# A change to a kernel

A Trainium2 kernel in raw Bass. Each change is traced through the code before it is run; then its result is given, and at the end why.

## The kernel

This version passes the check below. Parts that the changes do not touch are left out, as marked.

~~~python
from contextlib import ExitStack
import numpy as np
import concourse.bass as bass
from concourse import mybir
ALU = mybir.AluOpType
ACT = mybir.ActivationFunctionType
F32 = mybir.dt.float32
F32R = mybir.dt.float32r
I32 = mybir.dt.int32
AX_X = mybir.AxisListType.X
P = 128
B, S, D = 8, 256, 256
KT = D // P
HALVES = S // P
T = B * HALVES
KV, H, HD = 77, 16, 16
HT = H // KT
# ... lines 18 to 21 left out
HG = HT // ROW_TILES
KC = KV * HG
VW = P + HT
# ... lines 25 to 39 left out
HC = CAP // 2
EPS = 1e-5
PIECE = 512
Q, K, V, O = range(4)
def flamingo_program(nc, x, ctx_t, attn_w, rows, cols, gates, router_w, w_first, w_second, xe, ye, v_d, out):
    with ExitStack() as scope:
        def sem(name):
            return scope.enter_context(nc.semaphore(name))
        def psum(name, shape):
            return scope.enter_context(nc.psum_tensor(name, shape, F32))
        place = [nc.sbuf_base + (-nc.sbuf_base) % 64]
        def sb(name, shape, dt=F32):
            size = int(np.prod(shape[1:])) * 4
            t = nc.alloc_sbuf_tensor_at(name, shape, dt, offset=place[0])
            place[0] += size + (-size) % 64
            return t
        xe = nc.dram_tensor("slot_rows", [XE_ROWS, ROW], F32, kind="Internal").ap()
        xs = sb("residual", [P, T, D])
        act_hi = sb("act_hi", [P, KT, B * S], F32R)
        act_lo = sb("act_lo", [P, KT, B * S], F32R)
# ... lines 60 to 64 left out
        before = sb("before", [P, P])
        ones = sb("ones", [P, P])
        earlier = sb("earlier", [P, 2, E1, T])
        head_mask = sb("head_mask", [P, HT])
        pair_mask = sb("pair_mask", [P, HG])
# ... lines 70 to 76 stand in the diff
        rw = sb("rw", [P, KT, 8])
        warm = sb("warm", [P, 1])
        order_w = sb("order_w", [P, E1])
# ... lines 80 to 82 left out
        phase = place[0]
        prob = [sb(f"prob{u}", [P, PT * P]) for u in range(4)]
        v_blk = sb("v_blk", [P, KT * PT, VW])
        ctx_all = sb("ctx_all", [P, KT, B * KV])
        first_ffn_end = max(place[0], phase + 4 * PIECE * 4 + 2 * M0 * S * 4)
        place[0] = first_ffn_end
        xn = sb("xn", [P, HALVES, D])
        xn_t = sb("xn_t", [P, KT, S])
# ... lines 91 to 96 left out
        place[0] = phase
# ... lines 98 to 104 left out
        place[0] = first_ffn_end
# ... lines 106 to 109 left out
        place[0] = first_hid
# ... lines 111 to 115 left out
        place[0] = late = max(place[0], end_attention)
        xn2 = sb("xn2", [P, HALVES, D])
        stage = sb("stage", [P, KT, S])
        o_t = sb("o_t", [P, KT, S])
# ... lines 120 to 127 left out
        mv2 = sb("mv2", [P, HALVES, 2])
        rstd2 = sb("rstd2", [P, HALVES])
        wa = sb("wa", [P, KT, 4, D])
        end_late = place[0]
# ... lines 132 to 142 stand in the diff
        den = sb("den", [P, T])
        gates12 = sb("gates12", [P, 2, T])
        pos = sb("pos", [P, 2 * T])
        first = sb("first", [P, 2 * T])
        keep = sb("keep", [P, 2 * T])
        slot = sb("slot", [P, 2 * T])
# ... lines 149 to 154 stand in the diff
        assert max(end_late, end_ffn) <= nc.sbuf_usable_end, (end_late, end_ffn, nc.sbuf_usable_end)
        def yg4(k, q):
# ... lines 157 to 161 left out
        bank = [psum(f"bank{i}", [P, 512]) for i in range(2)]
# ... lines 163 to 168 left out
        x_first, x_second, x_rest, small_in, rows_in, zero_out = (
            sem(n) for n in ("x_first", "x_second", "x_rest", "small_in", "rows_in", "zero_out"))
        wk_in, wv_in, wa_in, ctx_all_in = sem("wk_in"), sem("wv_in"), sem("wa_in"), [sem(f"ctx_all_in{i}") for i in range(2)]
        wq_in, k_first, kt_first = sem("wq_in"), sem("k_first"), sem("kt_first")
        v_out, v_pad = sem("v_out"), sem("v_pad")
        v_in = [sem(f"v_in{i}") for i in range(KT)]
        raw_in = [sem(f"raw_in{i}") for i in range(9)]
        consts, masked, zeros, v_zero, tanh_done = sem("consts"), sem("masked"), sem("zeros"), sem("v_zero"), sem("tanh_done")
        sel_done = sem("sel_done")
        bias_done = sem("bias_done")
        stats_done, mv_done, eps_done, rstd_done, xn_ready, xnt_psum, xnt_ready = (
            sem(n) for n in ("stats_done", "mv_done", "eps_done", "rstd_done", "xn_ready", "xnt_psum", "xnt_ready"))
# ... lines 181 to 187 stand in the diff
            sem(n) for n in ("s_psum", "max_done", "sub_done", "exp_done", "recip_done"))
        pt_psum, pt_ready, v_psum, v_ready, pv_psum, oq_ready, ot_psum, ot_ready, o_psum, x_new = (
            sem(n) for n in ("pt_psum", "pt_ready", "v_psum", "v_ready", "pv_psum", "oq_ready", "ot_psum", "ot_ready",
                             "o_psum", "x_new"))
        x_ffn, xb_done = sem("x_ffn"), sem("xb_done")
        hi13, lo13, hi2, lo2, lo2_first = sem("hi13"), sem("lo13"), sem("hi2"), sem("lo2"), sem("lo2_first")
        gu_psum, silu_done, gu_free, hid_hi_done, hid_ready, tail_zero = (
            sem(n) for n in ("gu_psum", "silu_done", "gu_free", "hid_hi_done", "hid_ready", "tail_zero"))
        gu0_psum, silu0_done, prod0_done, hid0_high, hid0_ready = (
            sem(n) for n in ("gu0_psum", "silu0_done", "prod0_done", "hid0_high", "hid0_ready"))
        y0_psum, y0_kept, y0_moved, y0_done, y0_first = (
            sem(n) for n in ("y0_psum", "y0_kept", "y0_moved", "y0_done", "y0_first"))
        ys_psum, ys_done = sem("ys_psum"), sem("ys_done")
        home_ready, home_kept, home_next = sem("home_ready"), sem("home_kept"), sem("home_next")
        xe_load, xet_psum, xe_hi_done, xe_ready = sem("xe_load"), sem("xet_psum"), sem("xe_hi_done"), sem("xe_ready")
        yr_psum, yr_copied, y_stored = sem("yr_psum"), sem("yr_copied"), sem("y_stored")
        choice, route, e_done, pos_psum = sem("choice"), sem("route"), sem("e_done"), sem("pos_psum")
        sums_psum, sums_kept, earlier_done = sem("sums_psum"), sem("sums_kept"), sem("earlier_done")
        puts_ready, slots_ready = sem("puts_ready"), sem("slots_ready")
        scattered, rows_kept = sem("scattered"), sem("rows_kept")
        gathered = [sem(f"gathered{i}") for i in range(4)]
        added, final, stored = sem("added"), sem("final"), sem("stored")
        def staged(layer, g):
            return g + 1 - layer
# ... lines 212 to 248 left out
        def _(sp):
# ... lines 250 to 259 left out
            def place_values(g, dt):
                v_g = v_d[bass.ds(g, 1), :, :].rearrange("a k n -> (a k) n")
                if not isinstance(g, int) or g > 0:
                    sp.wait_ge(pv_psum, KT * g - KT + 1 + dt)
# ... lines 264 to 307 left out
            def context(half):
                part = slice(half * (B // 2), (half + 1) * (B // 2))
                sp.dma_start(ctx_all[:, :, half * HALF_KEYS:(half + 1) * HALF_KEYS],
                             ctx_t[:, :, part, :].rearrange("k p b n -> p k (b n)")).then_inc(ctx_all_in[half], 16)
# ... lines 312 to 314 left out
            matrix(0, Q).then_inc(wq_in, 16)
            context(1)
# ... lines 317 to 325 stand in the diff
                sp.dma_start(raw[:, m, :], w_first[e, m]).then_inc(raw_in[m], 16)
            def down_load(e, j):
# ... lines 328 to 332 left out
            def place_outputs(e):
                part, i = divmod(e, P // C0)
                sp.wait_ge(y0_kept, 2 * e + 4)
                for j in range(P // C0):
                    sp.dma_start(yh[i * C0:(i + 1) * C0, HALVES * j + part::HALVES * (P // C0), 0:D],
# ... lines 338 to 417 left out
        def _(pe):
# ... lines 419 to 436 left out
            def norm2_t(g):
                pe.wait_ge(xn2_ready, g + 1)
                transpose4(bank[0], xn2).then_inc(xn2t_psum, 1)
            def route_logits(g, o):
                pe.wait_ge(stage_ready, staged(1, g))
                for h in range(HALVES):
                    for kt in range(KT):
                        last = nc.tensor.matmul(o[:, h * 8:h * 8 + 8], stage[:, kt, h * P:(h + 1) * P], rw[:, kt, :],
                                                start=kt == 0, stop=kt == KT - 1)
                last.then_inc(logit_psum, 1)
            def scores(g, par, u, first):
# ... lines 448 to 450 left out
                for hg in range(ROW_TILES):
                    rows = slice(hg * HG * HD, (hg + 1) * HG * HD)
# ... lines 453 to 463 left out
            def weighted_values(g, dt):
# ... lines 465 to 470 left out
                last.then_inc(pv_psum, 1)
            def out_transposes(g):
                pe.wait_ge(oq_ready, KT * g + KT)
                transpose4(bank[0], o_q).then_inc(ot_psum, 1)
# ... lines 475 to 481 left out
            def queries(g):
                pe.wait_ge(xnt_ready, g + 1)
# ... lines 484 to 488 left out
            def values(layer, i, o):
                for c, t in enumerate(V_GROUPS[layer][i]):
                    for kt in range(KT):
                        last = nc.tensor.matmul(o[0:v_tile_rows(t), c * D:(c + 1) * D], ctx_all[:, kt, t * P:t * P + v_tile_rows(t)],
                                                wa[:, kt, V, :], start=kt == 0, stop=kt == KT - 1)
                last.then_inc(v_psum, 1)
            def attention_step(layer, b, n, par):
                g = b + B * layer
                start = layer == 0 and n == 0
                some = n != 0
                two = n is None or n >= 2
                three = n is None or n >= 3
                final_step = n == B - 1
                pe.wait_ge(qt_ready, KT * g + KT)
# ... lines 503 to 522 stand in the diff
                    pe.wait_ge(wv_in, 16)
                    values(0, 0, bank[1])
                if two:
                    pe.wait_ge(ot_ready, g - 1)
                if not final_step:
# ... lines 528 to 533 left out
                if start:
                    pe.wait_ge(kt_ready, 1)
                if layer == 0 and n == 1:
# ... lines 537 to 553 stand in the diff
                    pe.wait_ge(v_ready, 2)
                    values(0, 2, bank[1])
# ... lines 556 to 561 stand in the diff
            def warm_array():
                pe.wait_ge(consts, 1)
                for _ in range(WARM):
                    nc.tensor.matmul(bank_p[0][:, 0:P], ones[:], ones[:], start=True, stop=True)
            def attention(layer):
# ... lines 567 to 592 left out
                pe.wait_ge(oq_ready, KT * g)
                weighted_values(g, 0)
                if layer == 1:
                    pe.wait_ge(sub_done, 4 * g + 4)
                    shared_weights(0)
                    pe.wait_ge(lo_ready, B + PIECE // S)
                    pe.wait_ge(hi_ready, B + PIECE // S)
# ... lines 600 to 607 left out
                pe.wait_ge(oq_ready, KT * g + 1)
                weighted_values(g, 1)
                if layer == 0:
                    pe.wait_ge(wk_in, 32)
                    keys(0, 0, key_bank(0, 0))
                    pe.wait_ge(stage_ready, staged(layer, g - 2))
                else:
# ... lines 615 to 617 left out
                    pe.wait_ge(logit_done, B - 2)
# ... lines 619 to 629 left out
                else:
# ... lines 631 to 633 left out
                    pe.wait_ge(logit_done, B - 1)
                pe.wait_ge(stage_ready, staged(layer, g - 1))
# ... lines 636 to 697 left out
            def last_down(j):
                if j == 0:
                    pe.wait_ge(yr_copied, YR_FREE + TT * E1)
                    pe.wait_ge(xe_ready, 4 * (E1 + 1))
# ... lines 702 to 719 left out
            def slots_t(e, hf):
                pe.wait_ge(xe_load, 32 * (e + 1))
                for kt in range(KT):
                    n = 4 * e + KT * hf + kt
                    if not isinstance(e, int) or n >= KT:
                        pe.wait_ge(xe_ready, n - KT + 1)
# ... lines 726 to 729 left out
            def expert(e):
                for hf in range(2):
                    pe.wait_ge(xe_ready, 4 * e + KT * hf + KT)
# ... lines 733 to 790 left out
        def _(act):
            def split13(slot_f, n_load, at, width=PIECE):
                act.wait_ge(raw_in[slot_f], 16 * n_load)
                nc.scalar.activation(w_hi[:, at, 0:width], raw[:, slot_f, 0:width], ACT.Copy).then_inc(hi13, 1)
            def split2(slot_j, n_load, at):
                act.wait_ge(raw_in[slot_j], 16 * n_load)
                nc.scalar.activation(w_hi[:, at, :], raw[:, slot_j, :], ACT.Copy).then_inc(hi2, 1)
            def first_keys(half):
                act.wait_ge((k_first, k_psum)[half], 1)
                for dt in range(KT):
                    src = (score[dt], bank_p[dt])[half]
                    last = nc.scalar.activation(k_t[:, dt, half * HALF_KEYS:(half + 1) * HALF_KEYS], src[:, 0:HALF_KEYS], ACT.Identity,
                                                bias=bias_cols[:, 0, 1, dt:dt + 1])
                last.then_inc((kt_first, kt_ready)[half], 1)
            def keys(layer):
# ... lines 806 to 808 left out
                for dt in range(KT):
                    last = nc.scalar.activation(k_t[:, dt, :].rearrange("p (h n) -> p h n", h=2),
                                                score[dt][:].rearrange("p (h n) -> p h n", h=2)[:, :, 0:w], ACT.Identity,
                                                bias=bias_cols[:, layer, 1, dt:dt + 1])
                last.then_inc(kt_ready, 1)
# ... lines 814 to 825 stand in the diff
            def queries(layer, g):
                act.wait_ge(q_psum, g + 1)
                for dt in range(KT):
                    nc.scalar.activation(q_t[:, bass.ds(g % 2, 1), dt, :].rearrange("p a s -> p (a s)"),
                                         bank[0][:, dt * S:(dt + 1) * S], ACT.Identity,
                                         bias=bias_cols[:, layer, 0, dt:dt + 1]).then_inc(qt_ready, 1)
            def exps(g, u):
                act.wait_ge(sub_done, 4 * g + u + 1)
                pv = prob[u][:, 0:SC]
                nc.scalar.activation(pv, pv, ACT.Exp).then_inc(exp_done, 1)
            def probs_t(g, u):
                dt, qt = divmod(u, 2)
                for grp, (j, n) in enumerate(((0, 3), (3, 2))):
                    act.wait_ge(pt_psum, 8 * g + 2 * u + grp + 1)
                    at = dt * PT + j
                    nc.scalar.activation(prob_t[:, at:at + n, qt * P:(qt + 1) * P],
                                         bank_p[grp][:, 0:n * P].rearrange("p (j n) -> p j n", j=n), ACT.Copy).then_inc(pt_ready, 1)
            def out_t(layer, g):
                act.wait_ge(ot_psum, g + 1)
                for dt in range(KT):
                    last = nc.scalar.activation(o_t[:, dt, :], bank[0][:, dt * S:(dt + 1) * S], ACT.Identity,
                                                bias=bias_cols[:, layer, 2, dt:dt + 1])
                last.then_inc(ot_ready, 1)
            def values(layer, i, src):
                act.wait_ge(v_psum, len(V_GROUPS[0]) * layer + i + 1)
                for c, t in enumerate(V_GROUPS[layer][i]):
                    last = nc.scalar.activation(v_rows[0:v_tile_rows(t), t, :], src[0:v_tile_rows(t), c * D:(c + 1) * D], ACT.Copy)
                last.then_inc(v_ready, 1)
            def attention_step(layer, b, n):
                g = b + B * layer
                some = n != 0
# ... lines 857 to 871 stand in the diff
                if not final_step:
                    norm_t(g + 1)
                if layer == 0 and n == 0:
                    values(0, 1, bank[1])
                if n == 0:
                    queries(layer, g + 1)
                    exps(g, 0)
# ... lines 879 to 885 stand in the diff
                    p = bass.ds(b - 2, 1)
                    nc.scalar.activation(w_hi[:, p, :], raw[:, p, :], ACT.Copy).then_inc(hi13, 1)
                if layer == 1 and n is None:
                    nc.scalar.activation(w_hi[:, bass.ds(b + (FT - 3), 1), :], raw[:, bass.ds(b - 3, 1), :], ACT.Copy).then_inc(hi2, 1)
                if some and not final_step:
                    queries(layer, g + 1)
                probs_t(g, 1)
                exps(g, 2)
                if final_step:
                    out_t(layer, g - 1)
                exps(g, 3)
# ... lines 897 to 900 left out
            def keep_rows(b, g):
                act.wait_ge(xn2_ready, g + 1)
                nc.scalar.activation(yh[:, bass.ds(b * HALVES, HALVES), 0:D], xn2[:], ACT.Copy).then_inc(rows_kept, 1)
            def attention(layer):
# ... lines 905 to 930 left out
                if layer == 1:
                    shared_silu(0, 0)
# ... lines 933 to 939 stand in the diff
                    shared_silu(0, 1)
# ... lines 941 to 947 stand in the diff
                    keys(1)
                    act.wait_ge(xn2t_psum, B)
                    nc.scalar.activation(act_hi[:, :, (B - 1) * S:], bank[0][:].rearrange("p (k s) -> p k s", k=KT), ACT.Copy).then_inc(hi_ready, 1)
                    values(1, 2, bank_p[1])
# ... lines 952 to 958 stand in the diff
                act.wait_ge(gu_free, n + 2)
                nc.scalar.activation(silu[0:rows_n, buf, 0:width], src, ACT.Silu).then_inc(silu_done, 1)
            def first_silu(e, m):
# ... lines 962 to 965 left out
                nc.scalar.activation(silu0[0:rows_n, m % 4, :], banks[m][0:rows_n, 0:S], ACT.Silu).then_inc(silu0_done, 1)
            def first_high(e, par, m):
                act.wait_ge(prod0_done, M0 * e + m + 5)
                up = banks[m][64:P, 0:S] if m == 0 else banks[m][:, S:2 * S]
                nc.scalar.activation(hid0_hi[par][0:64 if m == 0 else P, m, :], up, ACT.Copy).then_inc(hid0_high, 1)
            def first_layer(e, par, before_it):
                for m in range(M0):
# ... lines 973 to 978 left out
                    if m == 1 and before_it:
# ... lines 980 to 982 left out
                        nc.scalar.activation(y0_rows[:, 1 - par, 0, :], bank_p[0][:, 0:D], ACT.Identity,
                                             scale=tanh_gate[:, 2:3]).then_inc(y0_kept, 1)
# ... lines 985 to 996 left out
            def hidden_high(n, f, at, width):
                act.wait_ge(gu_free, n + 4)
                nc.scalar.activation(hid_hi[:, f, at:at + width], prod[:, f % 2, 0:width], ACT.Copy).then_inc(hid_hi_done, 1)
# ... lines 1000 to 1011 left out
            def expert(e):
                for hf in range(2):
                    for f in range(FT):
                        n = GU_ROUTED + 2 * FT * e + FT * hf + f
                        silu_of(n, f % 2, banks[2 + 2 * (f % 2)][:, 0:HC], P, HC)
                        if hf > 0 or f > 0:
                            g = (f - 1) % FT
                            hidden_high(n - 1, g, HC * (hf if f > 0 else 0), HC)
                        if hf == 0 and f < 4:
                            split2(f, piece2_slot_load(e + 1, f), FT + f)
                        if hf == 1:
                            split13(f, piece13_slot_load(e + 2, f), f)
                        if hf == 1 and f == FT // 2:
                            slots_hi(e + 1, 0)
# ... lines 1026 to 1034 stand in the diff
            act.dma_start(bias_cols[:], cols).then_inc(small_in, 16)
            act.wait_ge(small_in, 32)
            nc.scalar.activation(tanh_gate[:], gate[:], ACT.Tanh).then_inc(tanh_done, 1)
# ... lines 1038 to 1048 left out
            for f in range(3, FT):
                if f == FT - 1:
                    act.wait_ge(sums_psum, 1)
                    nc.scalar.activation(tile_sums[0:T * E1, :, :].rearrange("p c n -> p (c n)"), bank[1][0:T * E1, 0:2 * P],
                                         ACT.Copy).then_inc(sums_kept, 1)
# ... lines 1054 to 1064 left out
        def _(dve):
# ... lines 1066 to 1077 left out
            def xs_row(b, h):
                return xs[:, bass.ds(b * HALVES + h, 1), :].rearrange("p a d -> p (a d)")
            def norm_stats(layer, b, first):
# ... lines 1081 to 1087 left out
                if not first:
                    dve.wait_ge(xn_ready, g)
                carry(g)
                row_stats(lambda h: xs_row(b, h), stats, stats_done, mv, mv_done, g)
            def normalise(src, dst, m, r, r_sem, done, g):
                dve.wait_ge(r_sem, g + 1)
                for h in range(HALVES):
                    last = nc.vector.tensor_scalar(dst[:, h, :], src(h), m[:, h, 0:1], r[:, h:h + 1], ALU.subtract, ALU.mult)
                last.then_inc(done, 1)
            def norm(layer, b, first):
                g = b + B * layer
# ... lines 1099 to 1125 stand in the diff
                of = mx[:, u].rearrange("p (g h) -> p g h", g=ROW_TILES)
                nc.vector.tensor_reduce(of, score_tiles(u).rearrange("p g (n h) -> p g h n", h=HG), AX_X, ALU.max).then_inc(max_done, 1)
                dve.wait_ge(max_done, 4 * g + u + 1)
                if not start:
                    dve.wait_ge(pt_psum, 8 * g - 8 + 2 * u + 2)
                nc.vector.tensor_tensor(by_tile(prob[u]), score_tiles(u).rearrange("p g (n h) -> p g n h", h=HG),
                                        of.unsqueeze(2).to_broadcast([P, ROW_TILES, KV, HG]), ALU.subtract).then_inc(sub_done, 1)
            def normalise_out(g, dt):
                dve.wait_ge(pv_psum, KT * g + dt + 1)
# ... lines 1135 to 1140 stand in the diff
            def add_attention(layer, b, g, o):
                dve.wait_ge(o_psum, g + 1)
                dve.wait_ge(xb_done, g + 1)
                two = xs[:, bass.ds(b * HALVES, HALVES), :].rearrange("p a d -> p (a d)")
                nc.vector.scalar_tensor_tensor(out=two, in0=o[:, 0:HALVES * D], scalar=tanh_gate[:, layer:layer + 1], in1=two,
                                               op0=ALU.mult, op1=ALU.add).then_inc(x_new, 1)
            def norm2_stats(b, g, first):
                dve.wait_ge(x_new, g + 1)
                if not first:
                    dve.wait_ge(xn2_ready, g)
                carry(g)
                row_stats(lambda h: xs_row(b, h), stats2, stats2_done, mv2, mv2_done, g)
            def keep_logits(b, src):
                dve.wait_ge(logit_psum, b + 1)
                nc.vector.tensor_copy(logits[:, bass.ds(b * HALVES, HALVES), :],
                                      src[:, 0:HALVES * 8].rearrange("p (h e) -> p h e", h=HALVES)).then_inc(logit_done, 1)
            def scale_rows():
                dve.wait_ge(tanh_done, 1)
                dve.wait_ge(rows_in, 32)
# ... lines 1160 to 1166 stand in the diff
                some = n != 0
                two = n is None or n >= 2
                three = n is None or n >= 3
# ... lines 1170 to 1180 stand in the diff
                    norm_stats(layer, b + 2, False)
                if two:
                    add_attention(layer, b - 2, g - 2, bank[1])
# ... lines 1184 to 1199 stand in the diff
                nc.vector.tensor_reduce(head_sel[:], ident[:].rearrange("p (n h) -> p h n", h=HT), AX_X, ALU.add).then_inc(sel_done, 1)
                dve.wait_ge(sel_done, 1)
# ... lines 1202 to 1206 left out
            def attention(layer):
                if layer == 1:
                    dve.wait_ge(y0_moved, 64 * (E0 - 1))
                    dve.wait_ge(y0_first, 1)
                    nc.vector.tensor_tensor(first_batch, first_batch, yh[:, 0:HALVES, 0:D], ALU.add).then_inc(x_ffn, 1)
# ... lines 1212 to 1232 left out
                normalise_out(g, 0)
                if layer == 0:
# ... lines 1235 to 1240 stand in the diff
                else:
                    normalise_out(g, 1)
                    keep_logits(B - 3, bank[0])
# ... lines 1244 to 1251 stand in the diff
                add_attention(layer, B - 1, g, bank[1])
# ... lines 1253 to 1259 stand in the diff
                    nc.vector.tensor_tensor(act_lo[:, :, (B - 1) * S:], bank[0][:].rearrange("p (k s) -> p k s", k=KT),
                                            act_hi[:, :, (B - 1) * S:].bitcast(F32), ALU.subtract).then_inc(lo_ready, 1)
                else:
                    for f in range(2, 4):
                        shared_hidden(0, f)
                    keep_logits(B - 1, bank[0])
            def product(n, buf, up, rows_n, width):
                dve.wait_ge(silu_done, n + 1)
                dve.wait_ge(hid_ready, hid_count(n - 2))
                nc.vector.tensor_tensor(prod[0:rows_n, buf, 0:width], silu[0:rows_n, buf, 0:width], up, ALU.mult).then_inc(gu_free, 1)
# ... lines 1270 to 1272 left out
            def hidden_low(n, buf, rows_n, hi, lo):
                dve.wait_ge(hid_hi_done, n + 1)
                nc.vector.tensor_tensor(lo, prod[0:rows_n, buf, 0:hi.shape[-1]], hi.bitcast(F32), ALU.subtract).then_inc(hid_ready, 1)
            def low13(n, slot_f, at):
                dve.wait_ge(hi13, n + 1)
                nc.vector.tensor_tensor(w_lo[:, at, :], raw[:, slot_f, :], w_hi[:, at, :].bitcast(F32), ALU.subtract).then_inc(lo13, 1)
            def low2(n, slot_j, at):
                dve.wait_ge(hi2, n + 1)
                nc.vector.tensor_tensor(w_lo[:, at, :], raw[:, slot_j, :], w_hi[:, at, :].bitcast(F32), ALU.subtract).then_inc(lo2, 1)
# ... lines 1282 to 1286 left out
            def first_product(e, m):
# ... lines 1288 to 1290 left out
                nc.vector.tensor_tensor(up, silu0[0:rows_n, m % 4, :], up, ALU.mult).then_inc(prod0_done, 1)
            def first_low(e, par, m):
# ... lines 1293 to 1295 left out
                nc.vector.tensor_tensor(hid0_lo[par][0:rows_n, m, :], up, hid0_hi[par][0:rows_n, m, :].bitcast(F32),
                                        ALU.subtract).then_inc(hid0_ready, 1)
            def first_layer(e, par, before_it):
                for m in range(M0):
# ... lines 1300 to 1302 left out
                    if m == 1 and before_it:
# ... lines 1304 to 1306 left out
                        nc.vector.tensor_scalar(y0_rows[:, 1 - par, 1, :], bank_p[1][:, 0:D], tanh_gate[:, 2:3], None,
                                                ALU.mult).then_inc(y0_kept, 1)
                    if 2 <= m <= 3:
# ... lines 1310 to 1312 left out
                        nc.vector.tensor_tensor(w_lo[:, w, :], raw[:, M0 + j, :], w_hi[:, w, :].bitcast(F32),
                                                ALU.subtract).then_inc(lo2_first, 1)
# ... lines 1315 to 1331 left out
            def shared_add(c, j):
                dve.wait_ge(ys_psum, 4 * c + j + 1)
                two = xs[:, 4 * c + j, :]
                src = last_banks[j] if c == EARLY else bank_p[j % 2]
                nc.vector.scalar_tensor_tensor(out=two, in0=src[:, 0:D], scalar=tanh_gate[:, 3:4], in1=two,
                                               op0=ALU.mult, op1=ALU.add).then_inc(ys_done, 1)
# ... lines 1338 to 1344 left out
                for j in range(4):
                    shared_add(c, j)
# ... lines 1347 to 1354 stand in the diff
                nc.vector.tensor_scalar(one, xe_in[:, :, D], float(NOWHERE), None, ALU.add).then_inc(home_ready, 1)
            def expert(e):
                for hf in range(2):
                    for f in range(FT):
                        n = GU_ROUTED + 2 * FT * e + FT * hf + f
                        product(n, f % 2, banks[2 + 2 * (f % 2) + 1][:, 0:HC], P, HC)
                        if hf > 0 or f > 0:
                            g, at = (f - 1) % FT, HC * (hf if f > 0 else 0)
                            hidden_low(n - 1, g % 2, P, hid_hi[:, g, at:at + HC], hid_lo[:, g, at:at + HC])
                            routed_low(e, hf if f > 0 else 0, g)
                        if hf == 1 and f == FT // 2:
                            slots_lo(e + 1, 0)
                hidden_low(GU_ROUTED + 2 * FT * e + 2 * FT - 1, (FT - 1) % 2, P, hid_hi[:, FT - 1, HC:CAP], hid_lo[:, FT - 1, HC:CAP])
# ... lines 1368 to 1375 left out
            def routing_choices():
# ... lines 1377 to 1381 left out
                dve.wait_ge(logit_done, B)
# ... lines 1383 to 1399 left out
                nc.vector.tensor_tensor(e_dif[:], top[:, 1, :], top[:, 0, :], ALU.subtract).then_inc(e_done, 1)
# ... lines 1401 to 1412 left out
            def routing_slots(steps):
# ... lines 1414 to 1422 left out
                nc.vector.tensor_scalar(slot_put[:], pos[:], float(2 * SLOTS), None, ALU.add).then_inc(puts_ready, 1)
# ... lines 1424 to 1427 left out
                nc.vector.scalar_tensor_tensor(out=weight[:], in0=gates12[:].rearrange("p c t -> p (c t)"), scalar=tanh_gate[:, 3:4],
                                               in1=keep[:], op0=ALU.mult, op1=ALU.mult).then_inc(slots_ready, 1)
# ... lines 1430 to 1486 left out
        def _(pool):
            def rstd_of(m, r, eps_sem, r_sem, g, m_sem, eps=eps_tile):
                pool.wait_ge(m_sem, g + 1)
                nc.gpsimd.tensor_tensor(r[:], m[:, :, 1], eps, ALU.add).then_inc(eps_sem, 1)
# ... lines 1491 to 1494 left out
            def add_out_bias(layer, b):
# ... lines 1496 to 1500 left out
                two = xs[:, bass.ds(b * HALVES, HALVES), :]
                nc.gpsimd.tensor_tensor(two, two, row[:, layer, :].unsqueeze(1).to_broadcast([P, HALVES, D]), ALU.add).then_inc(xb_done, 1)
            def add_first_layer(b):
                two = xs[:, bass.ds(b * HALVES, HALVES), :]
                nc.gpsimd.tensor_tensor(two, two, yh[:, bass.ds(b * HALVES, HALVES), 0:D], ALU.add).then_inc(x_ffn, 1)
# ... lines 1506 to 1515 left out
            def act_low(b, g):
                pool.wait_ge(hi_ready, g + 1)
                settle(pool)
                nc.gpsimd.tensor_tensor(act_lo[:, :, bass.ds(b * S, S)], stage[:], act_hi[:, :, bass.ds(b * S, S)].bitcast(F32),
                                        ALU.subtract).then_inc(lo_ready, 1)
            def low_of(p, w):
                return nc.gpsimd.tensor_tensor(w_lo[:, w, :].rearrange("p a n -> p (a n)"), raw[:, p, :].rearrange("p a n -> p (a n)"),
                                               w_hi[:, w, :].rearrange("p a n -> p (a n)").bitcast(F32), ALU.subtract)
            def low(slot_f, at):
                return nc.gpsimd.tensor_tensor(w_lo[:, at, :], raw[:, slot_f, :], w_hi[:, at, :].bitcast(F32), ALU.subtract)
            def attention_step(layer, b, n):
                g = b + B * layer
                two = n is None or n >= 2
                three = n is None or n >= 3
                ahead = n is None or n < B - 2
                if n != B - 1:
                    keys_blocked(b + 1, g + 1)
                    if layer == 0 and n == 0:
# ... lines 1534 to 1547 stand in the diff
                    pool.wait_ge(hi2, b + (3 * E0 - 2))
                    settle(pool)
                    low_of(bass.ds(b - 3, 1), bass.ds(b + (FT - 3), 1)).then_inc(lo2, 1)
                if layer == 0 and two:
# ... lines 1552 to 1554 left out
                    nc.gpsimd.tensor_tensor(w_lo[:, p, :].rearrange("p a n -> p (a n)"), raw[:, p, :].rearrange("p a n -> p (a n)"),
                                            w_hi[:, p, :].rearrange("p a n -> p (a n)").bitcast(F32), ALU.subtract).then_inc(lo13, 1)
# ... lines 1557 to 1595 left out
            def shared_low(f):
                n = GU_SHARED + f
                pool.wait_ge(hid_hi_done, n + 1)
                nc.gpsimd.tensor_tensor(hid_lo[:, f, 0:PIECE], prod[:, f % 2, :], hid_hi[:, f, 0:PIECE].bitcast(F32),
                                        ALU.subtract).then_inc(hid_ready, 1)
# ... lines 1601 to 1635 left out
            nc.gpsimd.tensor_tensor(half_mask, head_mask[:, 0:HT // 2], head_mask[:, HT // 2:], ALU.add).then_inc(masked, 1)
            pool.wait_ge(masked, 5)
            nc.gpsimd.tensor_tensor(pair_mask[:], half_mask[:, 0:HG], half_mask[:, HG:], ALU.add).then_inc(masked, 1)
# ... lines 1639 to 1688 left out
def kernel(**inputs):
# ... lines 1690 to 1703 left out
    first = []
# ... lines 1705 to 1741 left out
~~~

## The check

Each version is built for the chip and then run in the instruction-level simulator with its race detector on. The run must end, and the outputs must be finite and agree with the reference within bounds. A version can fail by a data race, a semaphore race, a deadlock, NaN or inf, wrong values, a read of memory that it has not written, or a refusal by the build. The simulator fills memory that was never written with NaN and refuses most reads of bytes that still belong to an earlier tile. The race detector takes semaphore waits and drains, with what follows from them, as order. Queue order serves between TensorE's matmuls and transposes, except in the row-tile case below; on another engine it does not order a compute instruction's write after an earlier compute instruction's read, whatever the distance. It also counts as data races, when nothing orders them, two engines on one PSUM bank and 32-partition quadrant, reads included; two matmuls from different row tiles of one tiling mode into one bank and quadrant; and two Pool instructions in which different Q7 cores both read or both write the same 16 partitions, the cores being counted from each operand's start partition. A wait on an engine's compute instruction covers its earlier compute instructions. Most reads of SBUF or PSUM bytes last written under another tensor's name are refused, padding included.

## Change 1, to the kernel above

~~~diff
--- before.py
+++ after.py
@@ -70,7 +70,8 @@
         head_sel = sb("head_sel", [P, HT])
         halves_of = sb("halves_of", [P, 3, HALVES])
         neg_half, eps_tile, eps_twice = halves_of[:, 0], halves_of[:, 1], halves_of[:, 2]
-        row = sb("row", [P, 4, D])
+        row = sb("row", [P, 2, D])
+        ln_cols = sb("ln_cols", [P, 2, KT])
         bias_cols = sb("bias_cols", [P, 2, 3, KT])
         gate = sb("gate", [P, 4])
         tanh_gate = sb("tanh_gate", [P, 4])
@@ -132,11 +133,13 @@
         place[0] = late
         xe_hi = sb("xe_hi", [P, KT, CAP], F32R)
         xe_lo = sb("xe_lo", [P, KT, CAP], F32R)
+        routing = place[0]
         eq = sb("eq", [P, T, E1])
         cand = sb("cand", [P, T, E1])
         pick = sb("pick", [P, 2, E1, T])
         part = sb("part", [P, 2, E1, T])
         tile_sums = sb("tile_sums", [P, 2, P])
+        end_routing = place[0]
         top = sb("top", [P, 2, T])
         best = sb("best", [P, T])
         e_dif = sb("e_dif", [P, T])
@@ -149,6 +152,9 @@
         slot_put = sb("slot_put", [P, 2 * T], I32)
         weight = sb("weight", [P, 2 * T])
         end_ffn = place[0]
+        place[0] = routing
+        xe_rows = sb("xe_rows", [P, KT, HC])
+        assert place[0] <= end_routing
         yh_rows = yh[:].rearrange("p t n -> p (t n)")
         xe_in = yh_rows[0:TR, 0:TT * ROW].rearrange("p (j n) -> p j n", j=TT)
         y_out = yh_rows[:, TT * ROW:TT * (ROW + D)].rearrange("p (j n) -> p j n", j=TT)
@@ -181,7 +187,7 @@
         stats2_done, mv2_done, eps2_done, rstd2_done, xn2_ready, xn2t_psum, stage_ready, hi_ready, lo_ready = (
             sem(n) for n in ("stats2_done", "mv2_done", "eps2_done", "rstd2_done", "xn2_ready", "xn2t_psum",
                              "stage_ready", "hi_ready", "lo_ready"))
-        h_step = sem("h_step")
+        ln_in, xe_scaled = sem("ln_in"), sem("xe_scaled")
         logit_psum, logit_done = sem("logit_psum"), sem("logit_done")
         k_psum, kt_ready, kb_ready, q_psum, qt_ready = (sem(n) for n in ("k_psum", "kt_ready", "kb_ready", "q_psum", "qt_ready"))
         s_psum, max_done, sub_done, exp_done, recip_done = (
@@ -317,9 +323,13 @@
             matrix(0, V).then_inc(wv_in, 16)
             matrix(0, O).then_inc(wa_in, 16)
             sp.dma_start(xs[:, HALVES:2 * HALVES, :], x[:, HALVES:2 * HALVES, :]).then_inc(x_second, 16)
-            sp.dma_start(row[:], rows).then_inc(rows_in, 16)
+            sp.dma_start(row[:], rows[:, 0:2, :]).then_inc(rows_in, 16)
             sp.dma_start(rw[:], router_w).then_inc(rows_in, 16)
             sp.dma_start(xs[:, 2 * HALVES:, :], x[:, 2 * HALVES:, :]).then_inc(x_rest, 16)
+            for i in range(2):
+                for kt in range(KT):
+                    sp.dma_start(ln_cols[:, i, kt:kt + 1],
+                                 rows[0, 2 + i, kt * P:(kt + 1) * P].rearrange("(p o) -> p o", o=1)).then_inc(ln_in, 16)
             attention_loads(0)
             def gate_up_load(e, m):
                 sp.wait_ge(lo13, M0 * (e - 1) + m + 1)
@@ -503,20 +513,15 @@
                 pe.wait_ge(kb_ready, g + 1)
                 scores(g, par, 0, start)
                 scores(g, par, 1, start)
-                if three:
-                    norm2_t(g - 3)
                 if some:
                     prob_transposes(g - 1, 2)
-                if two:
-                    if three:
-                        pe.wait_ge(stage_ready, staged(layer, g - 3))
-                    out_transposes(g - 2)
-                if layer == 1 and three:
-                    route_logits(g - 3, bank[1][:, HALVES * VW:])
-                if some:
                     if layer == 0 and n == 1:
                         pe.wait_ge(v_ready, 3)
+                    if two:
+                        pe.wait_ge(oq_ready, KT * g - KT)
                     weighted_values(g - 1, 0)
+                if two:
+                    out_transposes(g - 2)
                 if some:
                     prob_transposes(g - 1, 3)
                 if start:
@@ -537,17 +542,23 @@
                     pe.wait_ge(wa_in, 16)
                 if some:
                     pe.wait_ge(oq_ready, KT * g - 1)
-                if layer == 1 and three:
-                    pe.wait_ge(logit_done, b - 2)
                 if two:
                     project_out(g - 2, bank[1])
+                if three:
+                    if not final_step:
+                        pe.wait_ge(xnt_ready, g + 2)
+                    norm2_t(g - 3)
                 scores(g, par, 2, start)
                 scores(g, par, 3, start)
                 prob_transposes(g, 0)
+                if three:
+                    pe.wait_ge(stage_ready, staged(layer, g - 3))
                 if some and not final_step:
                     queries(g + 1)
                 if final_step:
                     pe.wait_ge(x_new, g - 1)
+                    if layer == 1:
+                        route_logits(g - 3, bank[1][:, HALVES * VW:])
                     weighted_values(g - 1, 1)
                 prob_transposes(g, 1)
                 if start:
@@ -556,6 +567,8 @@
                 if some and not final_step:
                     if two:
                         pe.wait_ge(x_new, g - 1)
+                    if layer == 1 and three:
+                        route_logits(g - 3, bank[1][:, HALVES * VW:])
                     weighted_values(g - 1, 1)
                 if final_step:
                     out_transposes(g - 1)
@@ -814,12 +827,18 @@
             def norm_t(g):
                 act.wait_ge(xnt_psum, g + 1)
                 nc.scalar.activation(xn_t[:].rearrange("p k s -> p (k s)"), bank[0][:], ACT.Copy).then_inc(xnt_ready, 1)
-            def norm2_t(g, first):
+            def norm2_t(layer, g, first):
                 act.wait_ge(xn2t_psum, g + 1)
                 if not first:
                     act.wait_ge(lo_ready, g)
                     act.wait_ge(hi_ready, g)
-                nc.scalar.activation(stage[:].rearrange("p k s -> p (k s)"), bank[0][:], ACT.Copy).then_inc(stage_ready, 1)
+                if layer == 0:
+                    last = nc.scalar.activation(stage[:].rearrange("p k s -> p (k s)"), bank[0][:], ACT.Copy)
+                else:
+                    for kt in range(KT):
+                        last = nc.scalar.activation(stage[:, kt, :], bank[0][:, kt * S:(kt + 1) * S], ACT.Identity,
+                                                    scale=ln_cols[:, 0, kt:kt + 1], bias=ln_cols[:, 1, kt:kt + 1])
+                last.then_inc(stage_ready, 1)
             def high(layer, g, b):
                 act.wait_ge(stage_ready, staged(layer, g))
                 nc.scalar.activation(act_hi[:, :, bass.ds(b * S, S)], stage[:], ACT.Copy).then_inc(hi_ready, 1)
@@ -857,15 +876,12 @@
                 two = n is None or n >= 2
                 three = n is None or n >= 3
                 final_step = n == B - 1
-                if three:
-                    norm2_t(g - 3, layer == 0 and n == 3)
-                    high(layer, g - 3, b - 3)
                 if some:
                     probs_t(g - 1, 2)
+                    exps(g, 0)
                 if two:
                     out_t(layer, g - 2)
                 if some:
-                    exps(g, 0)
                     probs_t(g - 1, 3)
                 if layer == 0 and n == 0:
                     values(0, 0, bank[1])
@@ -879,7 +895,11 @@
                 exps(g, 1)
                 if layer == 1 and three:
                     keep_rows(b - 3, g - 3)
+                if three:
+                    norm2_t(layer, g - 3, layer == 0 and n == 3)
                 probs_t(g, 0)
+                if three:
+                    high(layer, g - 3, b - 3)
                 if layer == 1 and n in (0, 1):
                     split13(M0 + n, piece13_slot_load(0, M0 + n), M0 + n)
                 if layer == 0 and two:
@@ -933,7 +953,7 @@
                 probs_t(g, 3)
                 if layer == 0:
                     values(1, 0, banks[5])
-                norm2_t(g - 2, False)
+                norm2_t(layer, g - 2, False)
                 high(layer, g - 2, B - 3)
                 if layer == 1:
                     keep_rows(B - 3, g - 2)
@@ -941,7 +961,7 @@
                 out_t(layer, g)
                 if layer == 1:
                     keep_rows(B - 2, g - 1)
-                norm2_t(g - 1, False)
+                norm2_t(layer, g - 1, False)
                 high(layer, g - 1, B - 2)
                 if layer == 0:
                     values(1, 1, bank_p[0])
@@ -952,7 +972,7 @@
                 else:
                     shared_silu(0, 2)
                     keep_rows(B - 1, g)
-                    norm2_t(g, False)
+                    norm2_t(layer, g, False)
                     high(layer, g, B - 1)
             def silu_of(n, buf, src, rows_n, width):
                 act.wait_ge(gu_psum, n + 1)
@@ -1026,9 +1046,14 @@
                 hidden_high(GU_ROUTED + 2 * FT * e + 2 * FT - 1, FT - 1, HC, HC)
                 slots_hi(e + 1, 1)
             def slots_hi(e, hf):
+                part = slice(hf * HC, (hf + 1) * HC)
                 for kt in range(KT):
                     act.wait_ge(xet_psum, 4 * e + KT * hf + kt + 1)
-                    nc.scalar.activation(xe_hi[:, kt, hf * HC:(hf + 1) * HC], bank[kt][:, 0:HC], ACT.Copy).then_inc(xe_hi_done, 1)
+                    nc.scalar.activation(xe_rows[:, kt, :], bank[kt][:, 0:HC], ACT.Identity,
+                                         scale=ln_cols[:, 0, kt:kt + 1], bias=ln_cols[:, 1, kt:kt + 1]).then_inc(xe_scaled, 1)
+                for kt in range(KT):
+                    act.wait_ge(xe_scaled, 4 * e + KT * hf + kt + 1)
+                    nc.scalar.activation(xe_hi[:, kt, part], xe_rows[:, kt, :], ACT.Copy).then_inc(xe_hi_done, 1)
             def warm_up(function):
                 nc.scalar.activation(warm[:], gate[:, 0:1], function)
             act.dma_start(gate[:], gates).then_inc(small_in, 16)
@@ -1099,27 +1124,12 @@
                 if not first:
                     dve.wait_ge(xnt_psum, g)
                 normalise(lambda h: xs_row(b, h), xn, mv, rstd, rstd_done, xn_ready, g)
-            def centre2(b, g):
-                dve.wait_ge(xn2t_psum, g)
-                if not (isinstance(b, int) and b == 0):
+            def norm2(layer, b, g, first):
+                if not first:
+                    dve.wait_ge(xn2t_psum, g)
+                if layer == 1 and not (isinstance(b, int) and b == 0):
                     dve.wait_ge(rows_kept, b)
-                dve.wait_ge(mv2_done, g + 1)
-                for h in range(HALVES):
-                    last = nc.vector.scalar_tensor_tensor(out=xn2[:, h, :], in0=xs_row(b, h), scalar=mv2[:, h, 0:1], in1=row[:, 2, :],
-                                                          op0=ALU.subtract, op1=ALU.mult)
-                last.then_inc(h_step, 1)
-            def norm2(layer, b, g, first):
-                if layer == 0:
-                    if not first:
-                        dve.wait_ge(xn2t_psum, g)
-                    normalise(lambda h: xs_row(b, h), xn2, mv2, rstd2, rstd2_done, xn2_ready, g)
-                    return
-                dve.wait_ge(rstd2_done, g + 1)
-                dve.wait_ge(h_step, b + 1)
-                for h in range(HALVES):
-                    last = nc.vector.scalar_tensor_tensor(out=xn2[:, h, :], in0=xn2[:, h, :], scalar=rstd2[:, h:h + 1], in1=row[:, 3, :],
-                                                          op0=ALU.mult, op1=ALU.add)
-                last.then_inc(xn2_ready, 1)
+                normalise(lambda h: xs_row(b, h), xn2, mv2, rstd2, rstd2_done, xn2_ready, g)
             def max_sub(g, u, start):
                 if u % 2 == 0:
                     dve.wait_ge(s_psum, 4 * g + u + 2)
@@ -1135,6 +1145,8 @@
                 pv = bank[1][:, 0:HALVES * VW].rearrange("p (q c) -> p q c", q=HALVES)
                 nc.vector.reciprocal(recip[:], pv[:, :, P:]).then_inc(recip_done, 1)
                 dve.wait_ge(recip_done, KT * g + dt + 1)
+                if dt == 0 and not (isinstance(g, int) and g == 0):
+                    dve.wait_ge(ot_psum, g)
                 nc.vector.tensor_tensor(o_q[:, :, dt * P:(dt + 1) * P].rearrange("p q (h d) -> p q h d", d=HD),
                                         pv[:, :, 0:P].rearrange("p q (h d) -> p q h d", d=HD),
                                         recip[:].unsqueeze(3).to_broadcast([P, HALVES, HT, HD]), ALU.mult).then_inc(oq_ready, 1)
@@ -1160,7 +1172,6 @@
                 for i in range(2):
                     last = nc.vector.tensor_scalar(row[:, i, :], row[:, i, :], tanh_gate[:, i:i + 1], None, ALU.mult)
                 last.then_inc(bias_done, 1)
-                nc.vector.tensor_scalar(row[:, 2, :], row[:, 2, :], (1.0 + EPS) ** -0.5, None, ALU.mult)
             def attention_step(layer, b, n):
                 g = b + B * layer
                 start = layer == 0 and n == 0
@@ -1170,11 +1181,9 @@
                 final_step = n == B - 1
                 ahead = n is None or n < B - 2
                 max_sub(g, 0, start)
-                max_sub(g, 1, start)
                 if some:
                     normalise_out(g - 1, 0)
-                if layer == 1 and three:
-                    keep_logits(b - 3, bank[1][:, HALVES * VW:])
+                max_sub(g, 1, start)
                 if start:
                     scale_rows()
                 if ahead:
@@ -1184,16 +1193,19 @@
                     norm2_stats(b - 2, g - 2, layer == 0 and n == 2)
                 max_sub(g, 2, start)
                 if final_step:
-                    normalise_out(g - 1, 1)
+                    last_half(layer, b, g, three)
                 max_sub(g, 3, start)
-                if layer == 1 and two:
-                    centre2(b - 2, g - 2)
                 if two:
                     norm2(layer, b - 2, g - 2, layer == 0 and n == 2)
                 if ahead:
                     norm(layer, b + 2, False)
                 if some and not final_step:
-                    normalise_out(g - 1, 1)
+                    last_half(layer, b, g, three)
+            def last_half(layer, b, g, three):
+                if layer == 1 and three:
+                    dve.wait_ge(pv_psum, KT * g)
+                    keep_logits(b - 3, bank[1][:, HALVES * VW:])
+                normalise_out(g - 1, 1)
             first_batch = xs[:, 0:HALVES, :]
             def select_heads():
                 dve.wait_ge(masked, 1)
@@ -1235,6 +1247,8 @@
                     add_attention(layer, B - 2, g - 1, banks[4])
                     norm2_stats(B - 2, g - 1, False)
                     normalise_out(g, 1)
+                    dve.wait_ge(ln_in, 16 * 2 * KT)
+                    nc.vector.tensor_scalar(ln_cols[:, 0, :], ln_cols[:, 0, :], (1.0 + EPS) ** -0.5, None, ALU.mult)
                     for t in hid0_hi + hid0_lo:
                         last = nc.vector.memset(t[64:P, 0, :].bitcast(F32), 0.0)
                     last.then_inc(tail_zero, 1)
@@ -1244,8 +1258,6 @@
                     shared_hidden(0, 0)
                     add_attention(layer, B - 2, g - 1, bank_p[0])
                     norm2_stats(B - 2, g - 1, False)
-                if layer == 1:
-                    centre2(B - 2, g - 1)
                 norm2(layer, B - 2, g - 1, False)
                 if layer == 1:
                     shared_hidden(0, 1)
@@ -1253,7 +1265,6 @@
                 norm2_stats(B - 1, g, False)
                 if layer == 1:
                     keep_logits(B - 2, bank[0])
-                    centre2(B - 1, g)
                 norm2(layer, B - 1, g, False)
                 if layer == 0:
                     dve.wait_ge(hi_ready, B)
@@ -1347,8 +1358,9 @@
             def slots_lo(e, hf):
                 for kt in range(KT):
                     dve.wait_ge(xe_hi_done, 4 * e + KT * hf + kt + 1)
-                    nc.vector.tensor_tensor(xe_lo[:, kt, hf * HC:(hf + 1) * HC], bank[kt][:, 0:HC],
-                                            xe_hi[:, kt, hf * HC:(hf + 1) * HC].bitcast(F32), ALU.subtract).then_inc(xe_ready, 1)
+                    part = slice(hf * HC, (hf + 1) * HC)
+                    nc.vector.tensor_tensor(xe_lo[:, kt, part], xe_rows[:, kt, :],
+                                            xe_hi[:, kt, part].bitcast(F32), ALU.subtract).then_inc(xe_ready, 1)
             def slots_home(e):
                 dve.wait_ge(xe_load, 32 * (e + 1))
                 one = home_of[0:TR, bass.ds(e, 1), :].rearrange("p a j -> p (a j)")
@@ -1534,14 +1546,14 @@
                         pool.wait_ge(bias_done, 1)
                         add_out_bias(0, 0)
                     add_out_bias(layer, b + 1)
-                if three:
-                    act_low(b - 3, g - 3)
                 if layer == 1 and (n is None or n < B - 3):
                     add_first_layer(b + 3)
                 if ahead:
                     rstd_of(mv, rstd, eps_done, rstd_done, g + 2, mv_done)
                 if two:
                     rstd2_of(layer, g - 2)
+                if three:
+                    act_low(b - 3, g - 3)
                 if layer == 1 and n in (0, 1):
                     low13(PIECES0 + M0 + n, M0 + n, M0 + n)
                 if layer == 1 and (n is None or 3 <= n < B - 1):
~~~

### Trace

1. Hunks in order.
- SBUF: `row` shrinks to `[P, 2, D]`; `ln_cols [P, 2, KT]` is added; `xe_rows [P, KT, HC]` is laid over `eq`..`tile_sums`.
- Semaphores: `h_step` goes; `ln_in` and `xe_scaled` come.
- SP: `row` is loaded from `rows[:, 0:2, :]`, and four column DMAs fill `ln_cols`.
- PE step: `norm2_t(g - 3)` moves behind `project_out`, `weighted_values(g - 1, 0)` goes ahead of `out_transposes(g - 2)`, `route_logits` moves to just before `weighted_values(g - 1, 1)`, and two `logit_done`/`stage_ready` waits move or go.
- ACT: `norm2_t` applies scale and bias in layer 1; `exps(g, 0)` comes earlier, `norm2_t`/`high` later; `slots_hi` goes through `xe_rows`.
- DVE: `centre2` goes; `norm2` is one form; `normalise_out` gains an `ot_psum` wait; `last_half` holds `keep_logits`; `ln_cols` is scaled at layer 0's end; `slots_lo` reads `xe_rows`.
- Pool: `act_low` moves behind `rstd2_of`.

2. `ln_cols` load. Each DMA moves `rows[0, 2 + i, 128 values]` as `[128, 1]` into `ln_cols[:, i, kt:kt + 1]`: shapes match. Four DMAs add 64; DVE waits `16 * 2 * KT` = 64, the full total, so the shared semaphore is safe. Does ACT read the columns too early? Layer 1's first `norm2_t` waits `xn2t_psum` >= B+1. PE reaches that after `xn2_ready`, which DVE raises after its layer-0 tail, where the scaling sits. A wait on an engine's compute instruction covers its earlier compute instructions, and DVE waited `ln_in` before the scaling, so the scaling and the DMAs are ordered before ACT. `slots_hi` is later still.

3. Arithmetic. Before, layer 1 formed `(x - mean) * row2 * rstd + row3`, with row 2 scaled by `(1 + EPS) ** -0.5`. Now the plain normalised row is transposed, and feature p of tile kt is scaled by `ln_cols[p, 0, kt]` and shifted by `ln_cols[p, 1, kt]`; transposition puts features on partitions, so the index `kt * P + p` agrees. `keep_rows` now stores unscaled rows, and `slots_hi` applies the same affine after its transposes. Empty slots become the bias instead of zero; printed code sends home indices by `NOWHERE`, and such a slot's result belongs to no token. Only rounding changes.

4. `xe_rows` space: the overlay is checked by `assert place[0] <= end_routing`. It needs `8 * HC` bytes. With `T` = 16, the area is 384 * E1 + 1024 bytes: 4096 for E1 = 8, which admits HC = 512, the most a bank column range holds. `CAP` and `E1` stand in lines left out; nothing printed shows a shortfall.

5. `xe_rows` order. Writer: ACT after `xet_psum`. Half h's transposes on PE wait `xe_ready >= n - KT + 1`, so DVE has finished `slots_lo` for the same kt of the previous half, and that had waited `xe_hi_done`, after ACT's copy. Both readers are thus done. ACT's read of its own write waits `xe_scaled` at `4 * e + KT * hf + kt + 1`, exact. For the first use, the last routing readers of `pick`, `part` and `tile_sums` precede the slots, the slots precede the scatter, and the `xe_load` gather follows; the middle lines are left out, but the dependency is by data. All `[P, KT, HC]` is written under the new name before reading. DVE and ACT no longer share `bank[kt]`.

6. `bank[0]` in a middle step (n None). `qt_ready` at 2g+2 ends ACT's reading of the queries; `out_transposes(g - 2)` writes; `ot_ready` >= g-1 ends its reading; xn transposes write; `xnt_ready` >= g+2 ends that; `norm2_t(g - 3)` writes; `stage_ready` ends that; `queries(g + 1)` writes. In the final step there is no xn transpose, and `ot_ready` serves; `out_transposes(g - 1)` comes after the `stage_ready` wait. Every writer has its wait.

7. `bank[1]`. `weighted_values(g - 1, 0)` waits `oq_ready` 2g-2, i.e. `normalise_out(g - 2, 1)`, with `keep_logits` ahead of it on DVE. `project_out(g - 2)` waits 2g-1. Then `x_new` >= g-1 frees the bank for `route_logits` and `weighted_values(g - 1, 1)`. Does DVE read logits while PE writes the values? `dve.wait_ge(pv_psum, KT * g)`: the second half of g-1 is count 2(g-1)+2 = 2g, so PE is done. At n = 1, layer 0, `v_ready` 3 frees the bank. The removed `logit_done` wait is replaced by `oq_ready`.

8. `o_q`. PE now runs `weighted_values(g - 1, 0)` before `out_transposes(g - 2)`, so could `normalise_out(g - 1, 0)` overwrite `o_q` while being read? Its argument G = g-1 waits `ot_psum` >= g-1, the count of `out_transposes(g - 2)`. At n = 2, layer 0, G = 1 waits 1, raised in that step. Layer 1, n = 1: G = B waits B, from layer 0's tail. Tail: G = 2B-1 is met by the final step's `out_transposes(g - 1)`. `recip` is reused only after `oq_ready` reaches PE.

9. Deadlock. DVE: `max_sub 0`, then `normalise_out(g - 1, 0)` needs PE's values and `out_transposes(g - 2)`; neither waits on later DVE work of the step. ACT's `exps(g, 0)` needs `sub_done` 4g+1, already given. PE then needs ACT `out_t`, `norm_t`: both come in ACT order after `probs_t` of g-1, which PE issued. `norm2_t(g - 3)` needs `xn2_ready` from the previous step. Scores 2, 3 need only earlier subtractions. ACT's `norm2_t` needs `lo_ready` and `hi_ready` at g-3, both from the previous step. Final step: `last_half` before `max_sub 3` waits PE values that need `x_new` g-1, already issued by DVE, and `stage_ready`, given by ACT after `exps(g, 1)`. No cycle.

10. Pool. `rstd2_of(g - 2)` waits `mv2_done` from `norm2_stats`, which does not depend on this step's `act_low`. `act_low` still settles first and starts at partition 0. `stage` is rewritten only after `lo_ready`, `hi_ready`, and, via the next `xn2t_psum`, after `route_logits`.

11. `xn2` and `rstd2`. `norm2(b - 2)` waits `xn2t_psum` g-2, raised by this step's `norm2_t(g - 3)`, and in layer 1 `rows_kept` b-2, raised by `keep_rows(b - 3)`, earlier in ACT's order. In the tail, `rows_kept` B-2 comes from `keep_rows(B - 3)`. `mv2` and `rstd2` are rewritten only after `xn2_ready`. Per-partition scale and bias from `ln_cols` in SBUF are legal operands on ACT, with the data input from PSUM.

12. Weighing: no fault follows from the printed lines. The riskiest new access is the write of `o_q` behind the reordered transposes, closed by `dve.wait_ge(ot_psum, g)`; next is `xe_rows`, closed by PE's `xe_ready` wait. What remains open is in omitted lines, chiefly the overlay size. The forecast is that the version passes.

Verdict before the run: it passes the check (chance of passing: 82 in 100).

### Result

The version passed the check. It also gave the right result on a Trainium2 chip.

## Why change 1 passed

A near version failed with a data race:

~~~text
RaceCondition: Single-core race (core 0)
WRITE(o_q_101) without proper synchronization with prior op READ(o_q_101) which is PE instruction #157, but this WRITE is only synchronized with PE instructions through #156.
Prior Instruction I-1116 :  PE Matmult wait:S[oq_ready]>=2 out=[dt.float32@bank0_set:[[512, 128], [1, 128]]] in=[dt.float32@ident_56_set:[[128, 128], [1, 128]], dt.float32@o_q_101_set:[[512, 128], [1, 128]]] start_tensor_calc=True stop_tensor_calc=True is_transpose=True tile_size=(128, 128) tile_position=(0, 0) 
[cut]
~~~

From that version to this one:

~~~diff
--- before.py
+++ after.py
@@ -1146,4 +1146,6 @@
                 nc.vector.reciprocal(recip[:], pv[:, :, P:]).then_inc(recip_done, 1)
                 dve.wait_ge(recip_done, KT * g + dt + 1)
+                if dt == 0 and not (isinstance(g, int) and g == 0):
+                    dve.wait_ge(ot_psum, g)
                 nc.vector.tensor_tensor(o_q[:, :, dt * P:(dt + 1) * P].rearrange("p q (h d) -> p q h d", d=HD),
                                         pv[:, :, 0:P].rearrange("p q (h d) -> p q h d", d=HD),
~~~

The reordered PE stream is where this could most easily have broken. It now runs `weighted_values(g - 1, 0)` before `out_transposes(g - 2)`. `normalise_out(g - 1, 0)` writes the one buffer `o_q` after waiting `pv_psum`, which those values raise, while the later transposes still read `o_q`. In the kernel before the change, `out_transposes` was issued first, so the `pv_psum` wait covered its reads too.

The added `dve.wait_ge(ot_psum, g)`, taken when `dt == 0`, restores the order. For argument g-1 it waits for g-1, the count that `out_transposes(g - 2)` raises.

The near version differs only by lacking those two lines. Its message names a READ of `o_q` by PE #157, an `is_transpose` instruction waiting `oq_ready` >= 2, which is `out_transposes(0)`. The WRITE is ordered only through PE #156, likely the last matmul of `weighted_values(1, 0)`. The WRITE is then likely `normalise_out(1, 0)` in layer 0's step n = 2; the cut message does not name it.

The deciding rule comes from the check's text and the message: a semaphore wait on an engine's compute instruction covers its earlier compute instructions, not the one issued after the signal.

The trace in hindsight. The forecast was right. Step 8 decided it: it asked whether `normalise_out(g - 1, 0)` could overwrite `o_q`, and closed this with the `ot_psum` wait; the near version's race confirms that concern. Recounted: G = 1 waits 1, and the tail's G = 2B-1 waits 2B-1, the count after `out_transposes(2B - 2)`. Step 4's 384 * E1 + 1024 bytes is right, but the values of `E1`, `CAP` and `HC` are not printed (only `HC = CAP // 2` is); the pass settles that the overlay fits. Step 5's routing order and step 8's layer-0 tail rested partly on left-out lines; the pass settles both for the checker, and the chip run gave the right result.

To carry over. When a reorder lets a producer signal before another reader of a shared buffer is issued, check that the writer waiting on that signal is also ordered after that reader, for example by a wait for the reader's own completion count or for that of a later compute instruction on its engine, at the first trip and across the layer boundary.
